# A change to a kernel

A Trainium2 kernel in Tile for eight cores. Each change is traced through the code before it is run; then its result is given, and at the end why.

## The inputs

From the reference program:

~~~python
kernel_name = 'mk_conv_seq_d2_conv_nchw256_r2_7018dc'
~~~

The reference program's inputs, by name, type and shape, before any split over the cores:

~~~text
x: bfloat16 [4, 128, 32, 32]
L0_conv_W_in1: bfloat16 [512, 128]
L0_conv_conv_w1: bfloat16 [256, 4]
L0_conv_conv_b1: bfloat16 [256]
L0_conv_W_x1: bfloat16 [40, 256]
L0_conv_W_dt1: bfloat16 [256, 8]
L0_conv_b_dt1: bfloat16 [256]
L0_conv_A_log1: bfloat16 [256, 16]
L0_conv_D_skip1: bfloat16 [256]
L0_conv_W_out1: bfloat16 [128, 256]
L0_conv_W_in2: bfloat16 [512, 128]
L0_conv_conv_w2: bfloat16 [256, 4]
L0_conv_conv_b2: bfloat16 [256]
L0_conv_W_x2: bfloat16 [40, 256]
L0_conv_W_dt2: bfloat16 [256, 8]
L0_conv_b_dt2: bfloat16 [256]
L0_conv_A_log2: bfloat16 [256, 16]
L0_conv_D_skip2: bfloat16 [256]
L0_conv_W_out2: bfloat16 [128, 256]
L1_conv_gamma0: bfloat16 [128]
L1_conv_beta0: bfloat16 [128]
L1_conv_w0: bfloat16 [128, 128, 3, 3]
L1_conv_gamma1: bfloat16 [128]
L1_conv_beta1: bfloat16 [128]
L1_conv_w1: bfloat16 [128, 128, 3, 3]
~~~

## The kernel

This version passes the check below.

~~~python
import numpy as np
import ml_dtypes
import concourse.bass as bass
import concourse.tile as tile
from concourse import mybir
from concourse.masks import make_identity
from concourse.replica_groups import PhysicalAddress, get_dma_mask_from_physical, logical_to_physical_core_id
BF = mybir.dt.bfloat16
F32 = mybir.dt.float32
ACT = mybir.ActivationFunctionType
ALU = mybir.AluOpType
G8 = [list(range(8))]
CORES = ("core_a", "core_b", "hbm")
def input_shard_spec():
    return {"x": (None, CORES, None, None)}
def kernel(tc, ins, outs):
    nc = tc.nc
    out = outs[0]
    PSUM = bass.MemoryType.PSUM
    bfnp = ml_dtypes.bfloat16
    rows = np.arange(128)
    mx_np = np.zeros((128, 2, 16, 16), np.float32)
    for r in range(128):
        mx_np[r, (r // 16) % 2, r % 16, :] = 1.0
    mx_np = mx_np.astype(bfnp)
    cm_np = np.zeros((128, 8), np.float32)
    cm_np[rows, rows // 16] = 1.0
    cm_np = cm_np.astype(bfnp)
    gm_np = np.zeros((128, 2, 4, 4, 4), np.float32)
    for lb in range(4):
        gm_np[rows, 0, lb, rows // 32, lb] = 1.0 / 4096.0
        gm_np[rows, 1, lb, rows // 32, lb] = -1.0 / 4096.0
    gm_np = gm_np.reshape(128, 128)
    hm_np = np.zeros((8, 128, 2), np.float32)
    for r in range(8):
        hm_np[r, :, 0] = 0.0 if r % 2 == 0 else 1.0
        hm_np[r, :, 1] = 1.0 if r % 2 == 0 else 0.0
    mx_d = nc.inline_tensor(mx_np.reshape(128, 512), name="mx_c")
    cm_d = nc.inline_tensor(cm_np, name="cm_c")
    gm_d = nc.inline_tensor(gm_np, name="gm_c")
    hm_d = nc.inline_tensor(hm_np, name="hm_c")
    with (
        tc.tile_pool(name="cst", bufs=1) as cst,
        tc.tile_pool(name="wk", bufs=1) as wk,
        tc.tile_pool(name="dr", bufs=1, space=bass.MemoryType.DRAM) as dr,
    ):
        pid_act = nc.scalar.partition_id()
        pid_dve = nc.vector.partition_id()
        ident = cst.tile([128, 128], BF, name="ident")
        make_identity(nc, ident[:])
        xtok = wk.tile([128, 4, 128], BF, name="xtok")
        win = [cst.tile([128, 4, 128], BF, name=f"win{m}") for m in range(2)]
        cw = [cst.tile([128, 2, 4], BF, name=f"cw{m}") for m in range(2)]
        cb = [cst.tile([128, 2], BF, name=f"cb{m}") for m in range(2)]
        wx = [cst.tile([40, 256], BF, name=f"wx{m}") for m in range(2)]
        wdt = [cst.tile([128, 2, 8], BF, name=f"wdt{m}") for m in range(2)]
        bdt = [cst.tile([128, 256], BF, name=f"bdt{m}") for m in range(2)]
        alog = [cst.tile([128, 2, 16], BF, name=f"alog{m}") for m in range(2)]
        dsk = [cst.tile([128, 2], BF, name=f"dsk{m}") for m in range(2)]
        wout = [cst.tile([128, 256], BF, name=f"wout{m}") for m in range(2)]
        cwt = [cst.tile([128, 1152], BF, name=f"cwt{i}") for i in range(2)]
        mx = cst.tile([128, 2, 256], BF, name="mx")
        cmk = cst.tile([128, 8], BF, name="cmk")
        gm = cst.tile([128, 2, 4, 16], F32, name="gm")
        hm = cst.tile([128, 2], F32, name="hm")
        gb = cst.tile([128, 4], BF, name="gb")
        def W(n, m):
            return ins[f"L0_conv_{n}{m + 1}"]
        nc.sync.dma_start(out=xtok[:], in_=ins["x"][:, :, :, :].rearrange("b c (t r) w -> (c t) b (r w)", t=8))
        for m in range(2):
            nc.sync.dma_start(out=cw[m][:], in_=W("conv_w", m)[:, :].rearrange("(p k) j -> p k j", k=2))
            nc.sync.dma_start(out=win[m][:].rearrange("p (h k) c -> p h k c", h=2), in_=W("W_in", m)[:, :].rearrange("(h p k) c -> p h k c", h=2, k=2))
            nc.gpsimd.dma_start(out=alog[m][:], in_=W("A_log", m)[:, :].rearrange("(p k) n -> p k n", k=2))
        for m in range(2):
            nc.sync.dma_start(out=wx[m][:], in_=W("W_x", m)[:, :])
            nc.sync.dma_start(out=wdt[m][:], in_=W("W_dt", m)[:, :].rearrange("(p k) r -> p k r", k=2))
            nc.gpsimd.dma_start(out=cb[m][:], in_=W("conv_b", m)[:].rearrange("(p k) -> p k", k=2))
        for m in range(2):
            nc.gpsimd.memset(bdt[m][:], 0.0)
            nc.sync.dma_start(out=bdt[m][0:1, :], in_=W("b_dt", m)[:].unsqueeze(0))
        nc.sync.dma_start(out=mx[:], in_=mx_d[:, :].rearrange("p (a f) -> p a f", a=2))
        nc.sync.dma_start(out=cmk[:], in_=cm_d[:, :])
        for m in range(2):
            nc.sync.dma_start(out=dsk[m][:], in_=W("D_skip", m)[:].rearrange("(p k) -> p k", k=2))
        for m in range(2):
            nc.sync.dma_start(out=wout[m][:], in_=W("W_out", m)[:, :])
        par = cst.tile([128, 2, 2, 2], F32, name="par")
        aexp = cst.tile([128, 2, 32], F32, name="aexp")
        arep = cst.tile([128, 2, 2, 8, 16], BF, name="arep")
        abc = cst.tile([128, 2, 256], BF, name="abc")
        cwf = cst.tile([128, 2, 8], F32, name="cwf")
        gbf = cst.tile([128, 4], F32, name="gbf")
        onesE = cst.tile([128, 128], F32, name="onesE")
        one1 = cst.tile([128, 128], BF, name="one1")
        xT = wk.tile([128, 560], BF, name="xT")
        xS = wk.tile([128, 4, 128], BF, name="xS")
        xP = wk.tile([128, 4, 2, 8, 8], BF, name="xP")
        xcY = wk.tile([128, 2, 2, 4, 2, 8, 8], BF, name="xcY")
        perm = cst.tile([128, 2, 8, 8], BF, name="perm")
        wcT = cst.tile([128, 2, 2, 4, 128], BF, name="wcT")
        wzT = cst.tile([128, 2, 2, 128], BF, name="wzT")
        wxT = cst.tile([128, 2, 2, 40], BF, name="wxT")
        wxC = cst.tile([128, 2, 2, 8, 16], BF, name="wxC")
        wdtT = cst.tile([8, 2, 2, 128], BF, name="wdtT")
        wdd = cst.tile([128, 2, 2, 2, 128], BF, name="wdd")
        woT = cst.tile([128, 2, 2, 128], BF, name="woT")
        diagD = cst.tile([128, 2, 2, 128], BF, name="diagD")
        diagC = wk.tile([128, 2, 2, 4, 128], BF, name="diagC")
        sgn = cst.tile([128, 2, 1152], BF, name="sgn")
        esum = cst.tile([128, 2], F32, name="esum")
        ejk = cst.tile([128, 128], F32, name="ejk")
        cT = cst.tile([128, 2, 9, 128], BF, name="cT")
        eb = cst.tile([128, 2], F32, name="eb")
        enE = cst.tile([128, 1], F32, name="enE")
        gam1 = cst.tile([128, 1], F32, name="gam1")
        xc = wk.tile([128, 2, 2, 512], BF, name="xc")
        zs = wk.tile([128, 2, 4, 256], BF, name="zs")
        dt = wk.tile([128, 2, 4, 256], BF, name="dt")
        uT = wk.tile([128, 2, 4, 256], BF, name="uT")
        bcT = wk.tile([128, 2, 4, 32], BF, name="bcT")
        bc2 = wk.tile([128, 2, 4, 16], F32, name="bc2")
        cbs = wk.tile([128, 2, 4], F32, name="cbs")
        dcb = wk.tile([128, 2, 4, 128], BF, name="dcb")
        zz = wk.tile([128, 2048], BF, name="zz")
        BM8 = {}
        BD = [dr.tile([2, 128, 2048], BF, name=f"bd{m}") for m in range(2)]
        cm = wk.tile([128, 2, 8, 4, 2, 4, 8], BF, name="cm")
        xs = wk.tile([128, 4, 128], BF, name="xs")
        st = wk.tile([128, 4, 2], F32, name="st")
        sqj = wk.tile([128, 128], F32, name="sqj")
        big = wk.tile([128, 4736], BF, name="big")
        s128 = wk.tile([128, 3], F32, name="s128")
        sall = wk.tile([128, 9, 4], F32, name="sall")
        fall = [wk.tile([128, 8, 256], BF, name=f"fall{i}") for i in range(2)]
        xpad = wk.tile([128, 36, 34], BF, name="xpad")
        ypad = wk.tile([128, 18, 34], BF, name="ypad")
        hmx = cst.tile([128, 2, 2, 32], BF, name="hmx")
        sm = cst.tile([128, 12], F32, name="sm")
        ep0 = cst.tile([16, 3], F32, name="ep0")
        mhalf = cst.tile([128, 1], F32, name="mhalf")
        s16 = cst.tile([16, 3], F32, name="s16")
        bns = cst.tile([128, 2, 6], F32, name="bns")
        sv = cst.tile([128, 4], F32, name="sv")
        sg = cst.tile([128, 4], F32, name="sg")
        hx = cst.tile([128, 2, 2, 32], BF, name="hx")
        hy = cst.tile([128, 2, 32], BF, name="hy")
        res = wk.tile([128, 512], BF, name="res")
        fo = wk.tile([128, 2, 256], BF, name="fo")
        dm = wk.tile([128, 512], BF, name="dm")
        AE = [wk.tile([128, 4, 512], BF, name=f"ae{m}") for m in range(2)]
        man = tc.manual_schedule()
        man.__enter__()
        nc.vector.memset(dm[:], 0.0)
        nc.vector.tensor_copy(ejk[:, 2:3], dm[:, bass.ds(pid_dve, 1)])
        nc.scalar.activation(ejk[:, 1:2], dm[:, bass.ds(pid_act, 1)], ACT.Copy)
        nc.scalar.activation(ejk[:, 0:1], dm[:, 0:1], ACT.Exp)
        nc.gpsimd.memset(xT[:, 0:48], 0.0)
        nc.gpsimd.memset(one1[:], 0.0)
        nc.gpsimd.memset(one1[0:1, :], 1.0)
        nc.vector.memset(zz[:], 0.0)
        for m in range(2):
            for i in range(2):
                nc.sync.dma_start(out=BD[m][i, :, :], in_=zz[:])
        nc.sync.dma_start(out=gm[:].rearrange("p a b c -> p (a b c)"), in_=gm_d[:, :])
        for i, nm in enumerate(["gamma0", "beta0", "gamma1", "beta1"]):
            nc.sync.dma_start(out=gb[:, i : i + 1], in_=ins["L1_conv_" + nm][:].unsqueeze(1))
        scp = tc.alloc_tile_pool(name="scp", bufs=1)
        AT = {}
        DD = {}
        MODE = ["S", "P"]
        def aload(m, lb, t0=0, t1=8):
            if (m, lb) not in AT:
                AT[m, lb] = scp.tile([128, 8, 512], BF, name=f"a{m}", tag=f"a{m}", bufs=3)
            a = AT[m, lb]
            nc.sync.dma_start(
                out=a[:, t0:t1, :].rearrange("p t f -> p (t f)"),
                in_=DD[m][lb, :, 2 * t0 : 2 * t1, :].rearrange("s a d -> s (a d)").unsqueeze(1).broadcast_to([8, 16, (t1 - t0) * 512]),
            )
        def amul(eng, m, lb, t0, t1):
            a = AT[m, lb][:, t0:t1, :].rearrange("p t (q d) -> p (t q) d", q=2)
            eng.tensor_tensor(a, a, abc[:, m, :].unsqueeze(1).broadcast_to([128, 2 * (t1 - t0), 256]), op=ALU.mult)
        def aexpo(m, lb, t0, t1):
            a = AT[m, lb][:, t0:t1, :]
            nc.scalar.activation(a, a, ACT.Exp)
        def bload(m, lb, t0=0, t1=8):
            if t0 == 0:
                BM8[m, lb] = scp.tile([128, 8, 256], BF, name=f"bm8{m}", tag=f"bm8{m}", bufs=2)
            nc.sync.dma_start(out=BM8[m, lb][:, t0:t1, :].rearrange("p t f -> p (t f)"), in_=BD[m][lb % 2, :, 256 * t0 : 256 * t1])
        def bwrite(m, lb):
            bdv = BD[m][:]
            nc.sync.dma_start(
                out=bass.AP(tensor=bdv.tensor, offset=bdv.offset + (lb % 2) * 128 * 2048, ap=[[2048 + 16, 128], [1, 16]]),
                in_=bcT[:, m, lb, 0:16],
            )
        with tc.tile_pool(name="ps", bufs=1, space=PSUM) as ps, tc.tile_pool(name="sc", bufs=1) as sc:
            turn = {"x": 0, "t": 0}
            PT = {}
            def xtag():
                turn["x"] += 1
                return f"h{turn['x'] % 2}"
            def ttag():
                turn["t"] += 1
                return ("tr", "o")[turn["t"] % 2]
            def warm(n, tr=False):
                wu = ps.tile([128, 512], F32, name="wu", tag="tr" if tr else xtag(), bufs=1 if tr else 2)
                for _ in range(n):
                    nc.tensor.matmul(wu[:], dm[:, 0:128], dm[:], start=True, stop=True)
            def px(m, k):
                p = ps.tile([128, 512], F32, name="px", tag=xtag(), bufs=2)
                for j in range(4):
                    nc.tensor.matmul(p[:], wcT[:, m, k, j, :], xT[:, j * 16 : j * 16 + 512], start=(j == 0), stop=(j == 3))
                nc.scalar.activation(xc[:, m, k, :], p[:], ACT.Silu, bias=par[:, m, 0, k : k + 1])
            def diagc(m):
                nc.vector.tensor_copy(cwf[:, m, :], cw[m][:].rearrange("p k j -> p (k j)"))
                for k in range(2):
                    for j in range(4):
                        if m == 0 and k == 1:
                            nc.scalar.activation(diagC[:, m, k, j, :], ident[:], ACT.Copy, scale=cwf[:, m, k * 4 + j : k * 4 + j + 1])
                        else:
                            nc.vector.tensor_scalar(diagC[:, m, k, j, :], ident[:], cwf[:, m, k * 4 + j : k * 4 + j + 1], None, op0=ALU.mult)
            def pw(m, k):
                p = ps.tile([128, 512], F32, name="pw", tag="y", bufs=2)
                nc.tensor.matmul(p[:], win[m][:, k, :], diagC[:, m, k, :, :].rearrange("p j c -> p (j c)"), start=True, stop=True)
                w = wcT[:, m, k, :, :].rearrange("p j c -> p (j c)")
                if m == 0:
                    nc.scalar.activation(w, p[:], ACT.Copy)
                else:
                    nc.vector.tensor_copy(w, p[:])
            def wdt_t(m):
                ptd = ps.tile([8, 2, 128], BF, name="ptd", tag=ttag(), bufs=1)
                for k in range(2):
                    nc.tensor.transpose(ptd[:, k, :], wdt[m][:, k, :], ident[:])
                nc.vector.tensor_copy(wdtT[:, m, :, :], ptd[:])
            def wx_t(m):
                ptx = ps.tile([128, 2, 40], BF, name="ptx", tag=ttag(), bufs=1)
                for k in range(2):
                    nc.tensor.transpose(ptx[:, k, :], wx[m][:, k:256:2], ident[0:40, 0:40])
                nc.vector.tensor_copy(wxT[:, m, :, :], ptx[:])
                nc.vector.tensor_copy(wxC[:, m, :, :, :], wxT[:, m, :, 24:40].unsqueeze(2).broadcast_to([128, 2, 8, 16]))
            def pdd(m):
                p = ps.tile([128, 512], F32, name="pdd", tag="y", bufs=2)
                for k in range(2):
                    nc.tensor.matmul(p[:, k * 256 : (k + 1) * 256], wx[m][0:8, k:256:2], wdtT[:, m, :, :].rearrange("r k d -> r (k d)"), start=True, stop=True)
                nc.vector.tensor_copy(wdd[:, m, :, :, :].rearrange("p a b d -> p (a b d)"), p[:])
            def a_rep(m):
                nc.gpsimd.tensor_scalar(
                    arep[:, m, :, :, :],
                    aexp[:, m, :].rearrange("p (k n) -> p k n", k=2).unsqueeze(2).broadcast_to([128, 2, 8, 16]),
                    -1.0,
                    None,
                    op0=ALU.mult,
                )
            def a_t(m):
                pta = ps.tile([128, 2, 128], BF, name="pta", tag=ttag(), bufs=1)
                for k in range(2):
                    nc.tensor.transpose(pta[:, k, :], arep[:, m, k, :, :].rearrange("p s n -> p (s n)"), ident[:])
                nc.vector.tensor_copy(abc[:, m, :], pta[:].rearrange("p k d -> p (k d)"))
            def wz_t(m):
                ptz = ps.tile([128, 2, 128], BF, name="ptz", tag=ttag(), bufs=1)
                for k in range(2):
                    nc.tensor.transpose(ptz[:, k, :], win[m][:, 2 + k, :], ident[:])
                nc.vector.tensor_copy(wzT[:, m, :, :], ptz[:])
            def pz(m, h):
                p = ps.tile([128, 2, 256], F32, name="pz", tag=xtag(), bufs=2)
                for i in range(2):
                    lb = 2 * h + i
                    nc.tensor.matmul(p[:, i, :], xP[:, lb, :, :, :].rearrange("c q t s -> c (q t s)"), wzT[:, m, :, :].rearrange("p k d -> p (k d)"), start=(i == 0), stop=(i == 1), skip_group_check=True)
                nc.scalar.activation(zs[:, m, 2 * h : 2 * h + 2, :], p[:], ACT.Silu)
            def xproj(m):
                pb = ps.tile([128, 4, 32], F32, name="pb", tag="y", bufs=2)
                for lb in range(4):
                    for k in range(2):
                        nc.tensor.matmul(pb[:, lb, :], xc[:, m, k, lb * 128 : (lb + 1) * 128], wxT[:, m, k, 8:40], start=(k == 0), stop=(k == 1))
                nc.vector.tensor_copy(bcT[:, m, :, :], pb[:])
            def cmask_pe(m):
                pr = ps.tile([128, 512], F32, name="pr", tag=ttag(), bufs=1)
                PT["c", m] = pr
                for k in range(2):
                    nc.tensor.matmul(pr[:], wxC[:, m, k, :, :].rearrange("p s n -> p (s n)"), xc[:, m, k, :], start=(k == 0), stop=(k == 1))
            def cmask(m):
                prv = PT["c", m][:].rearrange("p (l t q s) -> p l t q s", t=4, q=2, s=8)
                for tp in range(4):
                    nc.vector.tensor_tensor(
                        cm[:, m, :, tp, :, tp, :],
                        prv[:, :, tp, :, :],
                        cmk[:].unsqueeze(1).unsqueeze(1).broadcast_to([128, 8, 2, 8]),
                        op=ALU.mult,
                    )
            def xcy(m):
                for k in range(2):
                    for q in range(2):
                        nc.gpsimd.tensor_copy(
                            xcY[:, m, k, :, q, :, :],
                            xc[:, m, k, :].rearrange("c (a t q s) -> c a t q s", a=4, t=8, q=2)[:, :, :, q, :],
                        )
            def pdt(m, h):
                p = ps.tile([128, 2, 256], F32, name="pdt", tag=xtag(), bufs=2)
                nc.tensor.matmul(
                    p[:].rearrange("p i (k d) -> p i k d", k=2),
                    one1[:],
                    bdt[m][:].rearrange("a (d k) -> a k d", k=2).unsqueeze(1).broadcast_to([128, 2, 2, 128]),
                    start=True,
                    stop=False,
                    skip_group_check=True,
                )
                for i in range(2):
                    lb = 2 * h + i
                    for kk in range(2):
                        nc.tensor.matmul(
                            p[:, i, :],
                            xc[:, m, kk, lb * 128 : (lb + 1) * 128],
                            wdd[:, m, kk, :, :].rearrange("p k d -> p (k d)"),
                            start=False,
                            stop=(i == 1 and kk == 1),
                            skip_group_check=True,
                        )
                nc.scalar.activation(dt[:, m, 2 * h : 2 * h + 2, :], p[:], ACT.Softplus)
            def dwrite(m, lb):
                nc.sync.dma_start(out=DD[m][lb, :, :, :].rearrange("s a d -> a s d"), in_=dt[:, m, lb, :])
            def umul_pe(m, h):
                ptc = ps.tile([128, 2, 2, 128], BF, name="ptc", tag=ttag(), bufs=1)
                PT[m, h] = ptc
                for i in range(2):
                    for k in range(2):
                        lb = 2 * h + i
                        nc.tensor.transpose(ptc[:, i, k, :], xc[:, m, k, lb * 128 : (lb + 1) * 128], ident[:])
            def umul(m, h):
                nc.vector.tensor_tensor(
                    uT[:, m, 2 * h : 2 * h + 2, :],
                    dt[:, m, 2 * h : 2 * h + 2, :],
                    PT[m, h][:].rearrange("p a k d -> p a (k d)"),
                    op=ALU.mult,
                )
            def wo_pe(m):
                pto = ps.tile([128, 2, 128], BF, name="pto", tag=ttag(), bufs=1)
                PT["wo", m] = pto
                for k in range(2):
                    nc.tensor.transpose(pto[:, k, :], wout[m][:, k:256:2], ident[:])
            def wo_act(m):
                nc.scalar.activation(woT[:, m, :, :], PT["wo", m][:], ACT.Copy)
            def early(m, t):
                early_pe(m, t)
                early_dve(m, t)
            def early_pe(m, t):
                pfd = ps.tile([128, 2, 256], F32, name="pfd", tag="y", bufs=2)
                j = t // 2
                for q in range(2):
                    nc.tensor.matmul(
                        pfd[:, q, :],
                        mx[32 * j : 32 * j + 32, t % 2, q * 128 : (q + 1) * 128],
                        dt[32 * j : 32 * j + 32, m, 0, :],
                        start=(q == 0),
                        stop=(q == 1),
                        skip_group_check=True,
                    )
                PT["e", m, t] = pfd
            def early_dve(m, t):
                pfd = PT["e", m, t]
                nc.vector.tensor_tensor(
                    AE[m][:, t, :].rearrange("p (q d) -> p q d", q=2),
                    pfd[:],
                    abc[:, m, :].unsqueeze(1).broadcast_to([128, 2, 256]),
                    op=ALU.mult,
                )
            def eexp(m, t):
                nc.scalar.activation(AE[m][:, t, :], AE[m][:, t, :], ACT.Exp)
            def dcbs(lb):
                for m in range(2):
                    if MODE[m] == "P":
                        nc.vector.tensor_scalar(dcb[:, m, lb, :], perm[:].rearrange("p q t s -> p (q t s)"), cbs[:, m, lb : lb + 1], None, op0=ALU.mult)
            for m in range(2):
                DD[m] = dr.tile([4, 8, 16, 256], BF, name=f"dd{m}")
            warm(5)
            diagc(0)
            for m in range(2):
                nc.scalar.activation(aexp[:, m, :], alog[m][:].rearrange("p k n -> p (k n)"), ACT.Exp)
            pxt = ps.tile([128, 4, 128], BF, name="pxt", tag=ttag(), bufs=1)
            for b in range(4):
                nc.tensor.transpose(pxt[:, b, :], xtok[:, b, :], ident[:])
            nc.vector.tensor_copy(
                xT[:, 48:560].rearrange("c (l g b) -> c b g l", g=4, b=4),
                pxt[:].rearrange("c b (g l) -> c b g l", g=4),
            )
            for q in range(2):
                nc.gpsimd.tensor_copy(
                    xP[:, :, q, :, :],
                    xT[:, 48:560].rearrange("c (a t q s) -> c a t q s", a=4, t=8, q=2)[:, :, :, q, :],
                )
            nc.vector.tensor_copy(par[:, 0, 0, :], cb[0][:])
            nc.vector.tensor_copy(par[:, 1, 0, :], cb[1][:])
            a_rep(0)
            a_rep(1)
            for m in range(2):
                nc.gpsimd.memset(cm[:, m, :, :, :, :, :], 0.0)
            for m in range(2):
                nc.gpsimd.tensor_copy(par[:, m, 1, :], dsk[m][:])
                for k in range(2):
                    nc.gpsimd.tensor_scalar(diagD[:, m, k, :], ident[:], par[:, m, 1, k : k + 1], None, op0=ALU.mult)
            big_ready = [nc.gpsimd.memset(big[:, 0:64], 0.0), nc.gpsimd.memset(big[:, 4160:4736], 0.0)]
            cc_open = tc.collective(replica_groups=G8, shared_outs=[big[:], s128[:], sall[:], fall[0][:], fall[1][:]], sems=5)
            cc = cc_open.__enter__()
            nc.gpsimd.tensor_copy(perm[:].rearrange("p q t s -> p t q s"), ident[:].rearrange("p (t q s) -> p t q s", t=8, q=2))
            pw(0, 0)
            wz_t(0)
            wz_t(1)
            pw(0, 1)
            nc.scalar.activation(ejk[:, 0:1], dm[:, 0:1], ACT.Silu)
            diagc(1)
            px(0, 0)
            pw(1, 0)
            px(0, 1)
            pw(1, 1)
            wdt_t(0)
            wdt_t(1)
            px(1, 0)
            wx_t(0)
            wx_t(1)
            px(1, 1)
            pdd(0)
            pdd(1)
            pz(0, 0)
            pz(0, 1)
            xproj(0)
            pz(1, 0)
            pz(1, 1)
            xproj(1)
            a_t(0)
            a_t(1)
            bwrite(0, 0)
            bwrite(1, 0)
            bwrite(0, 1)
            bwrite(1, 1)
            for m in range(2):
                if MODE[m] == "P":
                    nc.vector.tensor_tensor(bc2[:, m, :, :], bcT[:, m, :, 0:16], bcT[:, m, :, 16:32], op=ALU.mult)
                    nc.vector.tensor_reduce(cbs[:, m, :], bc2[:, m, :, :], axis=mybir.AxisListType.X, op=ALU.add)
            cmask_pe(0)
            cmask(0)
            dcbs(0)
            pdt(0, 0)
            pdt(1, 0)
            pdt(0, 1)
            pdt(1, 1)
            early(0, 1)
            eexp(0, 1)
            umul_pe(0, 0)
            umul(0, 0)
            early(1, 1)
            umul_pe(1, 0)
            umul(1, 0)
            nc.scalar.activation(ejk[:, 0:1], dm[:, 0:1], ACT.Exp)
            xcy(0)
            xcy(1)
            nc.gpsimd.tensor_copy(
                xS[:].rearrange("c a (s t) -> c a t s", t=8),
                xT[:, 48:560].rearrange("c (a t s) -> c a t s", a=4, t=8),
            )
            nc.gpsimd.memset(onesE[:], 1.0 / 147456.0)
            for m in range(2):
                dwrite(m, 0)
                bload(m, 0, 0, 4)
            for h in range(2):
                for m in range(2):
                    aload(m, 0, 4 + 2 * h, 6 + 2 * h)
            for m in range(2):
                dwrite(m, 1)
            for m in range(2):
                bload(m, 0, 4, 8)
            for m in range(2):
                aload(m, 1, 0, 4)
            for lb in (2, 3):
                for m in range(2):
                    dwrite(m, lb)
            for m in range(2):
                bload(m, 1)
            for m in range(2):
                aload(m, 1, 4, 8)
            H = {}
            Y = {}
            BT = {}
            def bmat(m, l, h, last):
                lb, t = l // 8, l % 8
                for q in range(2):
                    nc.tensor.matmul(
                        h[:, q * 256 : (q + 1) * 256],
                        BM8[m, lb][:, t, q * 128 : (q + 1) * 128],
                        uT[:, m, lb, :],
                        start=(q == 0),
                        stop=(last and q == 1),
                        skip_group_check=True,
                    )
            def bstep(m, l):
                if l > 31 or (MODE[m] == "P" and l > 30):
                    return
                h = ps.tile([128, 512], F32, name=f"h{m}", tag=f"h{m}", bufs=2)
                if MODE[m] == "P":
                    H[m, l] = h[:]
                    bmat(m, l, h, l == 0)
                else:
                    bmat(m, l, h, True)
                    bt = sc.tile([128, 512], BF, name=f"b{m}", tag=f"b{m}", bufs=8)
                    H[m, l] = bt[:]
                    nc.scalar.activation(bt[:], h[:], ACT.Copy)
            def av(m, l):
                lb, t = l // 8, l % 8
                return AE[m][:, t, :] if l < 4 else AT[m, lb][:, t, :]
            def mstep(m, l):
                a = av(m, l)
                nc.vector.tensor_tensor(a, a, H[m, l - 1], op=ALU.mult)
                if l < 31 and MODE[m] == "P":
                    nc.tensor.matmul(H[m, l], ident[:], a, start=False, stop=True, skip_group_check=True)
            def hstep(m, l):
                if MODE[m] == "S":
                    nc.vector.tensor_tensor(H[m, l], av(m, l), H[m, l], op=ALU.add)
            def ystep(m, l):
                lb, t = l // 8, l % 8
                if MODE[m] == "P":
                    if l == 0:
                        return
                    a = av(m, l)
                else:
                    a = H[m, l]
                for q in range(2):
                    g = 2 * q + t // 4
                    nc.tensor.matmul(
                        Y[lb][32 * g : 32 * g + 32, m, :],
                        cm[:, m, l // 4, t % 4, q, :, :].rearrange("p a s -> p (a s)"),
                        a[:, q * 256 : (q + 1) * 256],
                        start=False,
                        stop=(t == 7 and q == 1),
                        skip_group_check=True,
                        tile_position=(0, 32 * g),
                    )
            def yinit(lb):
                y = ps.tile([128, 2, 256], F32, name="y", tag="y", bufs=2)
                Y[lb] = y
                for m in range(2):
                    for k in range(2):
                        nc.tensor.matmul(y[:, m, k * 128 : (k + 1) * 128], xcY[:, m, k, lb, :, :, :].rearrange("d q t s -> d (q t s)"), diagD[:, m, k, :], start=(m == 0 and k == 0), stop=False, skip_group_check=True)
                    if MODE[m] == "P":
                        nc.tensor.matmul(y[:, m, :], dcb[:, m, lb, :], uT[:, m, lb, :], start=False, stop=False, skip_group_check=True)
            YGS = {}
            def op_gate(lb):
                yg = sc.tile([128, 4, 128], BF, name="yg", tag="yg", bufs=2)
                YGS[lb] = yg
                nc.vector.tensor_tensor(yg[:].rearrange("p (m k) d -> p m (k d)", m=2), Y[lb][:], zs[:, :, lb, :], op=ALU.mult)
            def op_trans(lb):
                pyt = ps.tile([128, 4, 128], BF, name="pyt", tag="tr", bufs=1)
                for i in range(4):
                    nc.tensor.transpose(pyt[:, i, :], YGS[lb][:, i, :], ident[:])
                PT["y", lb] = pyt
            def op_ygt(lb):
                pyt = PT["y", lb]
                ygT = sc.tile([128, 4, 128], BF, name="ygT", tag="ygT", bufs=2)
                nc.scalar.activation(
                    ygT[:].rearrange("p i (q s t) -> p (i q) t s", q=2, t=8),
                    pyt[:].rearrange("p i (q t s) -> p (i q) t s", q=2, t=8),
                    ACT.Copy,
                )
                YGS[lb] = ygT
            def op_out(lb):
                po = ps.tile([128, 128], F32, name="po", tag="o", bufs=1)
                nc.tensor.matmul(po[:], xS[:, lb, :], ident[:], start=True, stop=False)
                for i in range(4):
                    nc.tensor.matmul(po[:], YGS[lb][:, i, :], woT[:, i // 2, i % 2, :], start=False, stop=(i == 3))
                PT["o", lb] = po
            def op_send(lb):
                po = PT["o", lb]
                nc.scalar.activation(xs[:, lb, :], po[:], ACT.Copy, accum_out=st[:, lb, 0:1])
                incs.append(
                    cc.remote_dma_broadcast_einops(
                        big[lb::4, 64:4160].rearrange("p (b t f) -> p b t f", b=4, t=8),
                        xs[:, lb, :],
                        remote_sem=cc.sems[0],
                        repeat="R (g b t) f -> S (R g) b t f",
                        sizes={"b": 4, "t": 8},
                    )
                )
                nc.scalar.activation(sqj[:], po[:], ACT.Square, accum_out=st[:, lb, 1:2])
            def unit(U):
                r = U % 8
                return r % 2, 1 + U // 8, (r // 2) * 2, (r // 2) * 2 + 2
            def cv_sgn(eng, i, h):
                if h == 0:
                    eng.tensor_scalar(sgn[:, i, :], cwt[i][:], 3.0e38, 1.0, op0=ALU.mult, op1=ALU.min)
                else:
                    eng.tensor_scalar(sgn[:, i, :], sgn[:, i, :], -1.0, None, op0=ALU.max)
            def cv_trans(i, g):
                sv_ = sgn[:, i, :].rearrange("o (i a) -> o a i", a=9)
                pcw = ps.tile([128, 3, 128], BF, name="pcw", tag=f"h{g % 2}" if i == 0 else ("h1", "tr", "h1")[g], bufs=1 if i and g == 1 else 2)
                for j in range(3):
                    nc.tensor.transpose(pcw[:, j, :], sv_[:, g * 3 + j, :], ident[:])
                if g == 1:
                    nc.vector.tensor_copy(cT[:, i, g * 3 : g * 3 + 3, :], pcw[:])
                else:
                    nc.scalar.activation(cT[:, i, g * 3 : g * 3 + 3, :], pcw[:], ACT.Copy)
            PEE = {}
            def cv_mean_pe(i):
                sv_ = sgn[:, i, :].rearrange("o (i a) -> o a i", a=9)
                wv_ = cwt[i][:].rearrange("o (i a) -> o a i", a=9)
                pee = ps.tile([128, 128], F32, name="pee", tag=("o", "tr")[i], bufs=1)
                PEE[i] = pee
                for j in range(9):
                    nc.tensor.matmul(pee[:], sv_[:, j, :], wv_[:, j, :], start=(j == 0), stop=(j == 8))
            def cv_mean(i):
                nc.vector.scalar_tensor_tensor(ejk[:], PEE[i][:], 1.0, ident[:], op0=ALU.mult, op1=ALU.mult, accum_out=esum[:, i : i + 1])
            def cv_fin_pe():
                PEE[2] = ps.tile([128, 2], F32, name="pe", tag="o", bufs=1)
                nc.tensor.matmul(PEE[2][:], onesE[:], esum[:], start=True, stop=True)
            def cv_fin():
                nc.vector.tensor_copy(eb[:], PEE[2][:])
                nc.vector.tensor_scalar(enE[:], eb[:, 0:1], eb[:, 0:1], 1.0e-30, op0=ALU.mult, op1=ALU.max)
                nc.vector.reciprocal(enE[:], enE[:])
                nc.vector.tensor_scalar(sall[:, 8, 2:3], enE[:], 8.0e-5, None, op0=ALU.mult)
            dve_x = {l: [] for l in range(40)}
            pe_x = {l: [] for l in range(40)}
            act_x = {l: [] for l in range(40)}
            pool_x = {l: [] for l in range(40)}
            sp_x = {l: [] for l in range(40)}
            for t in (4, 6):
                pool_x[0].append(lambda t=t: amul(nc.gpsimd, 0, 0, t, t + 2))
                dve_x[t - 3].append(lambda t=t: amul(nc.vector, 1, 0, t, t + 2))
                for m in range(2):
                    act_x[t - 2].append(lambda m=m, t=t: aexpo(m, 0, t, t + 2))
            for U in range(24):
                u = unit(U)
                if U in (2, 5, 7, 10, 13, 18, 21):
                    dve_x[U + 3].append(lambda u=u: amul(nc.vector, *u))
                else:
                    pool_x[max(U - 1, 0)].append(lambda u=u: amul(nc.gpsimd, *u))
                act_x[U + 5].append(lambda u=u: aexpo(*u))
            for lb in range(3):
                l0 = 8 * lb + 8
                dve_x[l0].append(lambda lb=lb: op_gate(lb))
                pe_x[l0 + 1].append(lambda lb=lb: op_trans(lb))
                act_x[l0 + 2].append(lambda lb=lb: op_ygt(lb))
                pe_x[l0 + 3].append(lambda lb=lb: op_out(lb))
                act_x[l0 + 4].append(lambda lb=lb: op_send(lb))
                pe_x[l0 - 2].append(lambda lb=lb: yinit(lb + 1))
            for m in range(2):
                sp_x[1].append(lambda m=m: aload(m, 2))
                sp_x[9].append(lambda m=m: aload(m, 3))
                for lb in (2, 3):
                    sp_x[7 * lb - 7].append(lambda m=m, lb=lb: bwrite(m, lb))
                for lb in (2, 3):
                    sp_x[8 * lb - 8].append(lambda m=m, lb=lb: bload(m, lb))
                sp_x[17].append(lambda m=m: nc.sync.dma_start(out=cwt[m][:], in_=ins[f"L1_conv_w{m}"][:, :, :, :].rearrange("o i a b -> o (i a b)")))
            for h in range(2):
                pool_x[26 + h].append(lambda h=h: cv_sgn(nc.gpsimd, 0, h))
            pool_x[30].append(lambda: [nc.gpsimd.memset(fall[0][:], 0.0), nc.gpsimd.memset(fall[1][:], 0.0)])
            pool_x[24].append(lambda: [nc.gpsimd.memset(xpad[:], 0.0), nc.gpsimd.memset(ypad[:], 0.0)])
            def small_prep():
                nc.gpsimd.tensor_copy(gbf[:], gb[:])
                nc.gpsimd.memset(ep0[:], 0.0)
                nc.gpsimd.memset(ep0[:, 1:2], 1e-5)
                nc.gpsimd.memset(mhalf[:], -0.5)
                nc.gpsimd.memset(sall[:, 8, :], 0.0)
                nc.gpsimd.tensor_scalar(gam1[:], gbf[:, 2:3], 8.0**0.5, None, op0=ALU.mult)
                nc.gpsimd.tensor_copy(hmx[:].rearrange("p a b w -> p a (b w)"), hm[:].unsqueeze(2).broadcast_to([128, 2, 64]))
            def hm_load():
                pid_pool = nc.gpsimd.partition_id()
                nc.gpsimd.dma_start(out=hm[:], in_=hm_d[bass.ds(pid_pool, 1), :, :].rearrange("a p f -> (a p) f"))
            pool_x[23].append(hm_load)
            pool_x[25].append(small_prep)
            for m in range(2):
                pe_x[7].append(lambda m=m: umul_pe(m, 1))
                dve_x[9 + m].append(lambda m=m: umul(m, 1))
                pe_x[5].append(lambda m=m: wo_pe(m))
                act_x[6 + m].append(lambda m=m: wo_act(m))
            for lb in range(1, 4):
                dve_x[max(1, 8 * lb - 4)].insert(0, lambda lb=lb: dcbs(lb))
            pe_x[2].append(lambda: [ystep(m, l) for l in range(3) for m in range(2)])
            def run(q, l):
                for f in q[l]:
                    f()
            incs = []
            if True:
                early(0, 2)
                early(1, 2)
                bstep(0, 0)
                bstep(1, 0)
                eexp(1, 1)
                bstep(0, 1)
                bstep(1, 1)
                eexp(0, 2)
                eexp(1, 2)
                for m in range(2):
                    early_pe(m, 3)
                cmask_pe(1)
                run(pool_x, 0)
                for l in range(1, 32):
                    mstep(0, l)
                    mstep(1, l)
                    if l == 1:
                        for m in range(2):
                            early_dve(m, 3)
                        bstep(0, 2)
                        for m in range(2):
                            eexp(m, 3)
                        cmask(1)
                        bstep(0, 3)
                        yinit(0)
                    run(act_x, l)
                    hstep(0, l)
                    run(dve_x, l)
                    bstep(1, l + 1)
                    bstep(0, l + 3)
                    if l > 2:
                        for m in range(2):
                            ystep(m, l)
                    run(pe_x, l)
                    run(pool_x, l)
                    run(sp_x, l)
                yg = sc.tile([128, 4, 128], BF, name="yg", tag="yg", bufs=2)
                ygT = sc.tile([128, 4, 128], BF, name="ygT", tag="ygT", bufs=2)
                for m in (1, 0):
                    nc.vector.tensor_tensor(yg[:, 2 * m : 2 * m + 2, :].rearrange("p k d -> p (k d)"), Y[3][:, m, :], zs[:, m, 3, :], op=ALU.mult)
                for m in (1, 0):
                    pyt = ps.tile([128, 2, 128], BF, name="pyt", tag="tr" if m else "o", bufs=1)
                    for k in range(2):
                        nc.tensor.transpose(pyt[:, k, :], yg[:, 2 * m + k, :], ident[:])
                    o_ = ygT[:, 2 * m : 2 * m + 2, :].rearrange("p i (q s t) -> p (i q) t s", q=2, t=8)
                    i_ = pyt[:].rearrange("p i (q t s) -> p (i q) t s", q=2, t=8)
                    if m:
                        nc.scalar.activation(o_, i_, ACT.Copy)
                    else:
                        nc.vector.tensor_copy(o_, i_)
                YGS[3] = ygT
                op_out(3)
                op_send(3)
                pst = ps.tile([16, 3], F32, name="pst", tag="y", bufs=2)
                for lb in range(3):
                    nc.tensor.matmul(pst[:, 0:2], gm[:, 0, lb, :], st[:, lb, :], start=(lb == 0), stop=False, skip_group_check=True)
                    nc.tensor.matmul(pst[:, 2:3], gm[:, 1, lb, :], st[:, lb, 0:1], start=False, stop=False, skip_group_check=True)
                cv_trans(0, 0)
                cv_trans(0, 1)
                nc.tensor.matmul(pst[:, 0:2], gm[:, 0, 3, :], st[:, 3, :], start=False, stop=False, skip_group_check=True)
                nc.tensor.matmul(pst[:, 2:3], gm[:, 1, 3, :], st[:, 3, 0:1], start=False, stop=True, skip_group_check=True)
                nc.vector.tensor_tensor(s16[:], pst[:], ep0[:], op=ALU.add)
                inc1 = cc.remote_dma_broadcast_einops(s128[:], s16[:], remote_sem=cc.sems[1], repeat="R p f -> S (R p) f")
                cc.wait_inc(cc.sems[0], sum(incs), acquire=[big[:]])
                cc.wait_inc(cc.sems[1], inc1, acquire=[s128[:]])
                for h in range(2):
                    cv_sgn(nc.vector, 1, h)
                cv_trans(0, 2)
                cv_mean_pe(0)
                cv_mean_pe(1)
                def warm2(n):
                    wu = ps.tile([128, 512], F32, name="wu", tag="y", bufs=2)
                    for _ in range(n):
                        nc.tensor.matmul(wu[:], dm[:, 0:128], dm[:], start=True, stop=True)
                warm2(4)
                nc.vector.scalar_tensor_tensor(sm[:, 0:1], s128[:, 2:3], s128[:, 0:1], s128[:, 1:2], op0=ALU.mult, op1=ALU.add)
                nc.gpsimd.tensor_tensor(sm[:, 1:2], sm[:, 0:1], mhalf[:], op=ALU.pow)
                nc.vector.tensor_tensor(sm[:, 2:3], s128[:, 2:3], gbf[:, 0:1], op=ALU.mult)
                nc.vector.tensor_tensor(sm[:, 3:4], sm[:, 1:2], gbf[:, 0:1], op=ALU.mult)
                nc.vector.scalar_tensor_tensor(sm[:, 4:5], sm[:, 2:3], sm[:, 1:2], gbf[:, 1:2], op0=ALU.mult, op1=ALU.add)
                sc0, bi0 = sm[:, 3:4], sm[:, 4:5]
                for r0, r1 in ((2, 13), (13, 18)):
                    nc.scalar.activation(
                        xpad[:, r0:r1, 1:33],
                        big[:, bass.ds(pid_act * 512 + 32 * r0, 32 * (r1 - r0))].rearrange("p (r w) -> p r w", w=32),
                        ACT.Relu,
                        bias=bi0,
                        scale=sc0,
                    )
                halo = big[:, bass.ds(pid_dve * 512, 1152)].rearrange("p (g r w) -> p g r w", g=2, w=32)[:, :, 0:2, :]
                nc.vector.tensor_scalar(hx[:], halo, sc0, bi0, op0=ALU.mult, op1=ALU.add)
                for g in range(2):
                    nc.vector.scalar_tensor_tensor(xpad[:, 18 * g : 18 * g + 2, 1:33], hx[:, g, :, :], 0.0, hmx[:, g, :, :], op0=ALU.max, op1=ALU.mult)
                nc.vector.tensor_copy(res[:], big[:, bass.ds(pid_dve * 512 + 64, 512)])
                cv_mean(0)
                cv_mean(1)
                pc1 = []
                for i, (r0, r1) in enumerate(((0, 10), (10, 16))):
                    p = ps.tile([128, r1 - r0, 32], F32, name="pc1", tag="h0", bufs=2)
                    pc1.append(p)
                    for j in range(9):
                        dy, dx = j // 3, j % 3
                        nc.tensor.matmul(p[:], cT[:, 0, j, :], xpad[:, r0 + 1 + dy : r1 + 1 + dy, dx : dx + 32], start=(j == 0), stop=(j == 8))
                    nc.vector.bn_stats(bns[:, i, :], p[:].rearrange("p r w -> p (r w)"))
                cv_fin_pe()
                pch = ps.tile([128, 2, 32], F32, name="pch", tag="h1", bufs=2)
                for j in range(9):
                    dy, dx = j // 3, j % 3
                    nc.tensor.matmul(pch[:], cT[:, 0, j, :], xpad[:, dy : dy + 18 : 17, dx : dx + 32], start=(j == 0), stop=(j == 8))
                nc.vector.bn_aggr(sv[:, 0:2], bns[:])
                nc.vector.scalar_tensor_tensor(sv[:, 2:3], sv[:, 0:1], sv[:, 0:1], sv[:, 1:2], op0=ALU.mult, op1=ALU.add)
                nc.vector.tensor_scalar(sv[:, 3:4], sv[:, 0:1], -0.125, None, op0=ALU.mult)
                inc2 = cc.remote_dma_broadcast_einops(sall[:, 0:8, :], sv[:], remote_sem=cc.sems[2], repeat="R p f -> S p R f")
                cc.wait_inc(cc.sems[2], inc2, acquire=[sall[:]])
                cv_fin()
                for g in range(3):
                    cv_trans(1, g)
                warm2(8)
                nc.vector.tensor_reduce(sg[:], sall[:].rearrange("p r f -> p f r"), axis=mybir.AxisListType.X, op=ALU.add)
                nc.vector.scalar_tensor_tensor(sm[:, 6:7], sg[:, 0:1], sg[:, 3:4], sg[:, 2:3], op0=ALU.mult, op1=ALU.add)
                nc.gpsimd.tensor_tensor(sm[:, 7:8], sm[:, 6:7], mhalf[:], op=ALU.pow)
                nc.vector.tensor_tensor(sm[:, 8:9], sg[:, 3:4], gam1[:], op=ALU.mult)
                nc.vector.tensor_tensor(sm[:, 9:10], sm[:, 7:8], gam1[:], op=ALU.mult)
                nc.vector.scalar_tensor_tensor(sm[:, 10:11], sm[:, 8:9], sm[:, 7:8], gbf[:, 3:4], op0=ALU.mult, op1=ALU.add)
                sc1, bi1 = sm[:, 9:10], sm[:, 10:11]
                for i, (r0, r1) in enumerate(((1, 11), (11, 17))):
                    nc.scalar.activation(ypad[:, r0:r1, 1:33], pc1[i][:], ACT.Relu, bias=bi1, scale=sc1)
                nc.vector.tensor_scalar(hy[:], pch[:], sc1, bi1, op0=ALU.mult, op1=ALU.add)
                nc.vector.scalar_tensor_tensor(ypad[:, 0:18:17, 1:33], hy[:], 0.0, hmx[:, :, 0, :], op0=ALU.max, op1=ALU.mult)
                for h in range(2):
                    pc2 = ps.tile([128, 8, 32], F32, name="pc2", tag="h1", bufs=2)
                    for j in range(9):
                        dy, dx = j // 3, j % 3
                        nc.tensor.matmul(pc2[:], cT[:, 1, j, :], ypad[:, 8 * h + dy : 8 * h + dy + 8, dx : dx + 32], start=(j == 0), stop=(j == 8))
                    nc.vector.scalar_tensor_tensor(fo[:, h, :], pc2[:].rearrange("p r w -> p (r w)"), eb[:, 1:2], res[:, 256 * h : 256 * h + 256], op0=ALU.mult, op1=ALU.add)
                ov = out[:, :, :, :].rearrange("b c (a h r) w -> h a c b (r w)", a=2, h=2)
                man.__exit__(None, None, None)
                for h in range(2):
                    nc.scalar.dma_start(out=ov[h, 0, :, 0:1, :], in_=fo[:, h : h + 1, :])
                    for arm in tc.SwitchCoreId([mybir.EngineType.Pool], n=512):
                        rank = arm.logical % 8
                        if rank == 0:
                            cc.wait_inc(cc.sems[3 + h], 7 * 8, acquire=[fall[h][:]])
                        else:
                            dst = PhysicalAddress.from_phys(
                                logical_to_physical_core_id(arm.logical - rank, arm.node_id_4), node_id=arm.node_id_4
                            )
                            mask, few = get_dma_mask_from_physical(arm.pa.phys, dst.phys), 0
                            while few.bit_count() < 8:
                                few |= mask & -mask
                                mask &= mask - 1
                            cc.remote_dma(
                                fall[h][:, rank, :],
                                fo[:, h, :],
                                remote_sem=cc.sems[3 + h],
                                pid=dst.pnc,
                                routing_id=dst.rid,
                                dma_engine_mask=few,
                            )
                    for a in range(2):
                        (nc.scalar if a else nc.sync).dma_start(out=ov[h, a, :, 1 - a :, :], in_=fall[h][:, 2 - a :: 2, :])
                cc_open.__exit__(None, None, None)
        scp.release()
~~~

## The check

Each version is built for the chip and then run in the instruction-level simulator with its race detector on. The run must end, and the outputs must be finite and agree with the reference within bounds. A version can fail by a data race, a semaphore race, a deadlock, NaN or inf, wrong values, a read of memory that it has not written, or a refusal by the build. The simulator fills memory that was never written with NaN and refuses most reads of bytes that still belong to an earlier tile. Tile gives a tile its slot at its first write; tiles of one tag take their slots in the order in which the code first writes them, while other ready work may be reordered; a deadlock over slots is found when the kernel is built. The race detector takes semaphore waits and drains, with what follows from them, as order. Queue order serves between TensorE's matmuls and transposes, except in the row-tile case below; on another engine it does not order a compute instruction's write after an earlier compute instruction's read, whatever the distance. It also counts as data races, when nothing orders them, two engines on one PSUM bank and 32-partition quadrant, reads included; two matmuls from different row tiles of one tiling mode into one bank and quadrant; and two Pool instructions in which different Q7 cores both read or both write the same 16 partitions, the cores being counted from each operand's start partition. A wait on an engine's compute instruction covers its earlier compute instructions. Most reads of SBUF or PSUM bytes last written under another tensor's name are refused, padding included.

## Change 1, to the kernel above

~~~diff
--- before.py
+++ after.py
@@ -397,7 +397,7 @@
                 for k in range(2):
                     nc.gpsimd.tensor_scalar(diagD[:, m, k, :], ident[:], par[:, m, 1, k : k + 1], None, op0=ALU.mult)
             big_ready = [nc.gpsimd.memset(big[:, 0:64], 0.0), nc.gpsimd.memset(big[:, 4160:4736], 0.0)]
-            cc_open = tc.collective(replica_groups=G8, shared_outs=[big[:], s128[:], sall[:], fall[0][:], fall[1][:]], sems=5)
+            cc_open = tc.collective(replica_groups=G8, shared_outs=[big[:], s128[:], sall[:], fall[0][:], fall[1][:]], sems=7)
             cc = cc_open.__enter__()
             nc.gpsimd.tensor_copy(perm[:].rearrange("p q t s -> p t q s"), ident[:].rearrange("p (t q s) -> p t q s", t=8, q=2))
             pw(0, 0)
@@ -830,6 +830,7 @@
                                 fall[h][:, rank, :],
                                 fo[:, h, :],
                                 remote_sem=cc.sems[3 + h],
+                                local_sem=cc.sems[5 + h],
                                 pid=dst.pnc,
                                 routing_id=dst.rid,
                                 dma_engine_mask=few,
~~~

### Trace

1. Hunks in order.
 - Hunk 1: `sems=5` becomes `sems=7` in `tc.collective(...)`, so indices 5 and 6 of `cc.sems` now exist. `shared_outs` is unchanged.
 - Hunk 2: `local_sem=cc.sems[5 + h]` is added to `cc.remote_dma` in the `else` arm of the switch. It touches semaphore 5 for h = 0 and 6 for h = 1. No tile, PSUM bank, pool tag, shape or slice changes.

2. Do the indices and the count fit? The loop is `for h in range(2)`, so `5 + h` is 5 then 6, and both lie inside seven. Existing uses are `sems[0]` for the normalized-input send, `sems[1]`, `sems[2]`, and `sems[3 + h]`, which is 3 and 4. No index is shared. The Trainium skill's overview gives 256 hardware semaphores per core, and two more is small growth. How many the build has already taken is not printed. The suspicion of an index overrun closes at `sems=7`.

3. Does the arrival protocol change? On rank 0 the line is `cc.wait_inc(cc.sems[3 + h], 7 * 8, acquire=[fall[h][:]])`. Each of ranks 1 to 7 reduces its mask with `while few.bit_count() < 8`, so eight engines take part and seven senders give 56. `remote_sem=cc.sems[3 + h]` still stands, so the sum is still 56. The destination `fall[h][:, rank, :]` is a separate column block for each rank: 1, 4 and 7 name different 256-element rows. The values and the arrival order at rank 0 are as before.

4. Is the data sent the same, and written before the send? `fo[:, h, :]` is written by the final `scalar_tensor_tensor` on VectorE before the switch. The operand and its name are unchanged. Output stores read `fo[:, h : h + 1, :]` and `fall[h][:, 2 - a :: 2, :]`, also unchanged. Nothing new is read, so no NaN or unwritten read arises from the change.

5. Who increments the new semaphores? On rank 1, h = 0 sends one DMA that names semaphore 5, and h = 1 sends one that names semaphore 6. Ranks 2 to 7 do the same. Rank 0 goes through its wait arm and issues no send, so its 5 and 6 stay at zero. Each semaphore has one DMA on a core, so two DMAs cannot fill each other's count. The hazard that the Trainium skill's DMA page gives for two DMAs in flight on one semaphore is absent.

6. Who waits on them? A search of the printed `wait_inc` calls gives `sems[0]` with `sum(incs)`, `sems[1]` with `inc1`, `sems[2]` with `inc2`, and `sems[3 + h]` with 56. No call names 5 or 6. The value returned by `cc.remote_dma` is dropped as well. A wait that can never be met is therefore not introduced by a printed line. A semaphore that rises with no consumer is.

7. What orders those increments with the end of the group? After the second trip comes `cc_open.__exit__(None, None, None)`. For 0 to 4 every increment is taken by a wait on the core that receives it before that exit. For 5 and 6 on ranks 1 to 7 the local completion comes from the DMA engines after the issue. The DMA page states that engines finish independently and that only the full semaphore count shows completion, so the issue on the Pool queue orders nothing. The increment is open when the exit is reached.

8. Could another wait cover it? Rank 0's wait on `sems[3 + h]` observes arrivals on rank 0, and no printed line carries that back to a sender. The following stores on ranks 1 to 7 read `fo` and `fall[h]`, and none depends on the send's local completion. Whether the exit or the tail drain waits for, clears or checks 5 and 6 is left out of the code. The suspicion stays open: a clear or reuse there has no printed wait behind it.

9. Could `fo` be overwritten while a send still reads it? `fo` is in `wk` with `bufs=1`, and after the switch no line writes it. A data race over the source closes there.

10. Weighing. Data, slots, arrival counts and operands hold. The weak point is a completion count given to `cc.sems[5 + h]` and never consumed on ranks 1 to 7 before the group that owns it is closed. The likeliest first failure is a semaphore race between that increment and the handling of the semaphores at the end. A clean run remains possible if the exit itself settles them, and a refusal by the builder over an unwaited semaphore is less likely. The forecast is a semaphore race, held with moderate confidence.

Verdict before the run: it fails with a semaphore race (chance of passing: 36 in 100).

### Result

The version failed with a semaphore race.

~~~text
concourse.bass_interp.WorkerRaceCondition: Worker process crashed during simulation: 2 (exit code 1), 3 (exit code 1), 4 (exit code 1), 5 (exit code 1), 6 (exit code 1), 7 (exit code 1), 8 (exit code 1)
Worker 2 raised bass_rust.SemaphoreRace: Pool (I-5307) clears semaphore 106:collective_5_88 from 8 to 0 but is not ordered after these increments of it, which may then land after it:
Pool (I-1448) (incremented it to 8)
(The other workers' errors are in this exception's `raised`, and on stderr.)
~~~

## Trying a fix

Steps 6 and 7 found this fault: Pool (I-5307) clears semaphore 106:collective_5_88 from 8 to 0 with nothing ordering it after I-1448, the local completion. A repair can announce that count of 8 for each `cc.sems[5 + h]` in the sending arm, so the kernel's end waits for both.

~~~diff
--- before.py
+++ after.py
@@ -836,4 +836,5 @@
                                 dma_engine_mask=few,
                             )
+                            cc.wait_inc(cc.sems[5 + h], 8, acquire_for_writing=[fo[:, h, :]])
                     for a in range(2):
                         (nc.scalar if a else nc.sync).dma_start(out=ov[h, a, :, 1 - a :, :], in_=fall[h][:, 2 - a :: 2, :])
~~~

Each sender now declares the 8 increments that its eight engines give, and every declared count is waited for at the kernel's end, before the clear. The join pads rank 0, which sends nothing, so its end wait can be met. The remaining risks are that declaring a write acquire on `fo`, which no later line writes, is refused or leaves the clear unordered. These weigh less than the direct match with the message. Chance of passing: 83 in 100.

The patched version passed the check.

The run confirms that the two announced counts are enough, though not on a chip, where the patched version was not run. The patch cures the fault: the kernel's end waits for both local completions before the clear. `fo` is never written later, so its acquire holds no printed line, and nothing of the change is given up. `block_collective=True` on the same call would also serve, but it would hold the h = 1 send.

## Why change 1 failed

The rule comes from the message: a clear of a semaphore must be ordered after every earlier increment of it. On `cc.sems`, `cc.wait_inc` without `block_collective=True` only announces a count, and there the end of the kernel waits for announced counts alone. Before the change `cc.remote_dma` gave no `local_sem`, so these increments did not exist, and every count on `sems[0]` to `sems[4]` was announced.

In the simulated run the clear found the full 8; on a chip (not run) nothing printed orders the increments before the clear, and they may land after it, as the message says.

The trace in hindsight. The forecast was right, and by the true cause. Steps 6 and 7 decided it: no call names 5 or 6, so "The increment is open when the exit is reached." Step 2's "normalized-input send" is false: `xs` is a plain Copy of `po`, and `sc0` and `bi0` are applied after arrival. Step 7's "every increment is taken by a wait" holds, though the wait is not at the `wait_inc` line: that only declares the count, and the later reads of `big`, `s128`, `sall` and `fall[h]` wait for it. Step 8 rested on a left-out line, the clear at the end. The failing result settles that doubt, and with it step 10's doubt whether the exit itself settles the counts; the patched version passes once they are announced.

To carry over. When a change makes a collective's semaphore gain a count, as a `local_sem` on `cc.remote_dma` does, check that the count is announced with `cc.wait_inc` on every path that raises it; otherwise, unless something else orders the increments, the clear at the end is not ordered after them.
